# A change to a kernel

A Trainium2 kernel in raw Bass. Each change is traced through the code before it is run; then its result is given, and at the end why.

## The inputs

From the reference program:

~~~python
kernel_name = 'mk_recurrent_d1_jaxref_r4_9cc255'
~~~

The reference program's inputs, by name, type and shape:

~~~text
L0_attn_u: float32 [8, 1024, 256]
L0_attn_D: float32 [256]
L0_attn_Lambda_re: float32 [64]
L0_attn_Lambda_im: float32 [64]
L0_attn_log_dt: float32 [256]
L0_attn_W_re: float32 [256, 64]
L0_attn_W_im: float32 [256, 64]
L0_ffn_w_gate: float32 [704, 256]
L0_ffn_w_up: float32 [704, 256]
L0_ffn_w_down: float32 [256, 704]
~~~

## The kernel

This version passes the check below. Parts that the changes do not touch are left out, as marked.

~~~python
from contextlib import ExitStack
import numpy as np
import concourse.bass as bass
from concourse import mybir
F32 = mybir.dt.float32
F16 = mybir.dt.float16
BF16 = mybir.dt.bfloat16
U32 = mybir.dt.uint32
ALU = mybir.AluOpType
ACT = mybir.ActivationFunctionType
AX_X = mybir.AxisListType.X
AX_XY = mybir.AxisListType.XY
RMAX = bass.bass_isa.ReduceOp.max
P = 128
SEQS, LSEQ, H = 8, 1024, 256
NT = SEQS * LSEQ // P
NP = NT // 2
BPS = LSEQ // P
TAPS = 128
NS = 64
I = 704
BLK = 16
NB = I // BLK
XB = H // BLK
KT = H // P
NC = 2 * (NB + XB)
RT = (I + P - 1) // P
NC11 = 2 * I // P
JO, JI = 8, 2
C4 = 4
NQ = H // C4
G8 = 8
EPS = 1e-5
TINY = 1e-12
SHRINK = 1.0 + 2.0 ** -22
XS = 2.0 ** 11
CS = 2.0 ** 8
MAGIC = 1.5 * 2.0 ** 23
SQ = 0.15625 * 2.0 ** 22
C0 = 1.375 * 2.0 ** 22
EXPONENT = 0x7F800000
class Steps:
    def __init__(self, eng, sem):
        self.eng, self.sem, self.n = eng, sem, 0
    def mark(self, ins):
        ins.then_inc(self.sem, 1)
        self.n = self.n + 1
        return ins
    def settle(self, upto=None):
        self.eng.wait_ge(self.sem, self.n if upto is None else upto)
def after(eng, sem, value):
    if not isinstance(value, int) or value > 0:
        eng.wait_ge(sem, value)
def build(nc, u, u_rev, D, Lre, Lim, logdt, Wre, Wim, wg, wu, wd, out):
    kpad = nc.dram_tensor("kpad", (H, 2, 3 * P), F16)
# ... lines 56 to 58 left out
    with ExitStack() as ctx:
        ctx.enter_context(nc.allow_non_contiguous_dma(reason="a small load of D"))
        def sb(name, shape, dt):
            return ctx.enter_context(nc.sbuf_tensor(name, shape, dt))
        def sem(name):
            return ctx.enter_context(nc.semaphore(name))
        xh = sb("xh", [P, NQ, 2, NT, C4], F16)
        gbuf = sb("gbuf", [P, NT, H], F32)
# ... lines 67 to 72 left out
        con = sb("con", [P, 8], F32)
# ... lines 74 to 76 left out
        def carve(words):
            used[0] += words
            assert used[0] <= 14336
            return work[:, used[0] - words:used[0]]
# ... lines 81 to 85 left out
        LATE = used[0]
# ... lines 87 to 94 left out
        by_blk = [v.rearrange("p (c k) -> p c k", k=BLK) for v in vb]
        d_bf, r_f16 = (rbuf.bitcast(dt).rearrange("p (c k) -> p c k", k=BLK) for dt in (BF16, F16))
        su = [0]
        def small(words):
            su[0] += words
            assert su[0] <= 864
            return sm[:, su[0] - words:su[0]]
        HB, XH = slice(0, 2 * NB), slice(2 * NB, NC)
        bm, s_, rs, fl = (small(NC) for _ in range(4))
        shi = small(NC).bitcast(BF16).rearrange("p (c i) -> p c i", i=JI)
        slo = small(NC).bitcast(F16).rearrange("p (c i) -> p c i", i=JI)
        mt, p2, ti = small(2), small(2), small(2)
        gsc = [small(2) for _ in range(2)]
        rs_c, nm_c = small(NT), small(NT)
        fin = [carved.rearrange("p (t h) -> p t h", t=4) for carved in (xT_words, xhl_words)]
        ps = ctx.enter_context(nc.psum_tensor("ps", [P, 4096], F32))
        p_gu = ps[:, 0:2 * I]
        p_hT = ps[:, 1536:1536 + I].bitcast(F16).rearrange("p (c t) -> p c t", c=NC11)
        p_hT2 = ps[:, 0:I].bitcast(F16).rearrange("p (c t) -> p c t", c=NC11)
        p_dn2 = ps[:, 3072:3072 + H]
        p_dn = ps[:, 2560:3072].rearrange("p (t h) -> p t h", t=2)
        p_cv = ps[:, 3072:3584].rearrange("p (c t) -> p c t", c=G8)
        p_xT = ps[:, 3584:4096].bitcast(F16).rearrange("p (t c k) -> p t c k", t=2, c=4)
        yv = xh[:, :, :, :, :].rearrange("p q a t c -> p (q a t c)").bitcast(F32).rearrange(
            "p (q t c) -> p q t c", q=NQ, t=NT)
        def by_four(tiles):
            return tiles.rearrange("p t (q c) -> p t q c", c=C4)
        def x_part(part, g):
            return xh[:, :, part, bass.ds(g * 4, 4), :].rearrange("p q t c -> p t q c")
        s_small = sem("s_small")
# ... lines 125 to 129 left out
        dve_n = sem("dve_n")
# ... lines 131 to 172 left out
        nm_ok = sem("nm_ok")
        fl_ok = sem("fl_ok")
        ln_ok = sem("ln_ok")
        a_xs = sem("a_xs")
        a_hi = sem("a_hi")
        a_lv = sem("a_lv")
        x_in = [sem(f"x_in{i}") for i in range(2)]
        x_n = sem("x_n")
        x_r = sem("x_r")
        x_hl = sem("x_hl")
        x_tp = sem("x_tp")
        x_tc = sem("x_tc")
        t_in = [sem(f"t_in{i}") for i in range(2)]
        cv_h = sem("cv_h")
        cv_e = sem("cv_e")
        gu_p = sem("gu_p")
        sg_a = sem("sg_a")
        h_v = sem("h_v")
        v_v = sem("v_v")
        sq_a = sem("sq_a")
        p2_v = sem("p2_v")
        gs_a = sem("gs_a")
        s_v = sem("s_v")
        sh_a = sem("sh_a")
        hl_v = sem("hl_v")
        hT_p = sem("hT_p")
        hT_a = sem("hT_a")
        dn_p = sem("dn_p")
        g_a = sem("g_a")
        f_in = [sem(f"f_in{i}") for i in range(2)]
        f_p = sem("f_p")
# ... lines 204 to 206 left out
        RW = RT * H
        WW = 2 * RW + 2 * I
        scr, late = [0], [LATE - 1024]
        def scratch(words):
            scr[0] += words
            assert scr[0] <= LATE - 1024
            return work[:, scr[0] - words:scr[0]]
        def lasting(words):
            late[0] += words
            assert late[0] <= LATE
            return work[:, late[0] - words:late[0]]
# ... lines 218 to 237 left out
        mxi, mxo, mp2, minv = (lasting(4) for _ in range(4))
# ... lines 239 to 250 left out
        W_MATS = ((0, nbk), (nbk, 2 * nbk), (2 * nbk, WW // BLK))
        W_COLS = (slice(0, RW), slice(RW, 2 * RW), slice(2 * RW, WW))
# ... lines 253 to 259 left out
        def by_block(words, b0, b1):
            sc = wrs[:, b0:b1].rearrange("p (b k) -> p b k", k=1).to_broadcast([P, b1 - b0, BLK])
            return words.rearrange("p (b k) -> p b k", k=BLK), sc
        def part_of(cols, out, part, width, scale):
            q = r_f16[:, cols, :].rearrange("p (t b) k -> p t (b k)", b=width // BLK)
            o = out[:, :, part * width:(part + 1) * width]
            sc = scale[:, cols, :].rearrange("p c (o i) -> p c o i", o=1)
            return q, o, sc.to_broadcast([P, cols.stop - cols.start, JO, JI])
        def columns(x, ch):
            return slice(0 if ch else 2 * NB, NC if x else 2 * NB)
        def pieces(x, ch):
            c = columns(x, ch)
            if not ch:
                return [c]
            middle = NC // 2 if x else NB
            return [slice(0, middle), slice(middle, c.stop)]
        def pieces_before(it):
            return 2 * it + 1 if not isinstance(it, int) or it > 0 else it + 2
        C_GATE, C_FLOOR, C_DOWN, C_CONV, C_ROUND = range(5)
# ... lines 279 to 288 left out
        NF = NT // 4
        S_CONV, S_OUT = NP // 4, NP // 4 * 3
        PEEL = 4
        FIRST = (NP - 2 - S_OUT) * 2 + 2
        @block.sync
        def _(sp):
            def load_x(p, par):
                after(sp, x_r, p - 1)
                sp.dma_start(xin[1 - par], u_t[:, bass.ds(p * 2, 2), :]).then_inc(x_in[par], 16)
# ... lines 298 to 324 left out
            def store_filter():
                sp.wait_ge(k_split, 2)
                for part, src in enumerate((kh, kl)):
                    for a in range(8):
                        sp.dma_start(
                            bass.AP(kpad, part * 3 * P + P - 1 + 16 * a, [[16 * 6 * P, 16], [6 * P, 16], [1, 16]]),
                            src[16 * a:16 * a + 16, :].rearrange("p (g b) -> p g b", b=16)).then_inc(k_dram, 16)
            def load_t(n, par):
                after(sp, cv_h, n - 1)
                sp.dma_start(tpl[par], bass.AP(kpad, n * (4 * 6 * P), [[1, P], [3 * P, 8], [1, 2 * P]])
                             ).then_inc(t_in[par], 16)
            def final_in(n, par):
                sp.dma_start(fin[par], u_t[:, bass.ds(n * 4, 4), :]).then_inc(f_in[par], 16)
            def final_out(n, par):
                sp.wait_ge(f_m[par], n // 2 * 16 + 16)
                sp.dma_start(out_t[:, 4 * n:4 * n + 4, :], gbuf[:, 4 * n:4 * n + 4, :]).then_inc(f_out, 16)
# ... lines 341 to 363 left out
            for it in range(S_OUT, NP - 1):
# ... lines 365 to 367 left out
                if it == NP - 2:
                    sp.wait_ge(x_tp, NP)
                    final_in(FIRST + 1, 1)
                    sp.wait_ge(gu_p, NT)
                    final_in(FIRST, 0)
                for par in range(2):
                    final_out(n + par, par)
            for n, (par, t0, t1) in enumerate(((0, 0, 4), (1, 0, 3), (1, 3, 4))):
                sp.wait_ge(f_l, n + 1)
                tile = 4 * (FIRST + par)
                sp.dma_start(out_t[:, tile + t0:tile + t1, :], fin[par][:, t0:t1, :]).then_inc(f_out, 16)
            sp.wait_ge(f_out, 16 * (FIRST + 3))
        @block.gpsimd
        def _(pool):
            own = Steps(pool, pool_n)
            nc.gpsimd.memset(dk, 0.0).then_inc(s_const, 1)
            for t in (id16[:], id32):
                own.mark(nc.gpsimd.memset(t, 0.0))
                own.settle()
                own.mark(nc.gpsimd.affine_select(out=t, in_=t, compare_op=ALU.not_equal, fill=1.0, base=0,
                                                 pattern=[[-1, P]], channel_multiplier=1))
            own.mark(nc.gpsimd.memset(flip, 0.0))
            own.settle()
            own.mark(nc.gpsimd.affine_select(out=flip, in_=flip, compare_op=ALU.not_equal, fill=1.0, base=1 - P,
                                             pattern=[[1, P]], channel_multiplier=1))
            nc.gpsimd.memset(zero, 0.0).then_inc(k_zero, 1)
            pool.wait_ge(k_zero, 1)
            def final(n, par):
                pool.wait_ge(g_a, n * 4 + 4)
                pool.wait_ge(cv_e, H // G8)
                gc = by_four(gbuf[:, 4 * n:4 * n + 4, :])
                yc = yv[:, :, 4 * n:4 * n + 4, :].rearrange("p q t c -> p t q c")
                nc.gpsimd.tensor_tensor(gc, gc, yc, ALU.mult).then_inc(f_p, 1)
                pool.wait_ge(f_p, n + 1)
                after(pool, f_m[par], n // 2 * 16)
                nc.gpsimd.dma_start(gbuf[:, 4 * n:4 * n + 4, :], u_t[:, 4 * n:4 * n + 4, :], accum_op=ALU.add
                                    ).then_inc(f_m[par], 16)
            pool.wait_ge(w_blk, 1)
            for words, b0, b1 in ((w_gu, 0, 2 * nbk), (w_dn, 2 * nbk, WW // BLK)):
                q, sc = by_block(words, b0, b1)
                nc.gpsimd.tensor_tensor(q, q, sc, ALU.mult).then_inc(w_v, 1)
            pool.wait_ge(w_max, 1)
            nc.gpsimd.partition_all_reduce(mxo[:, 0:3], mxi[:, 0:3], P, RMAX).then_inc(w_all, 1)
            pool.wait_ge(k_wt, 1)
            pool.wait_ge(k_sin, 4)
            for m in range(2):
                rows = uu[:, 16 + 8 * m:24 + 8 * m, :]
                own.mark(nc.gpsimd.tensor_tensor(rows, rows, wt[:, m, :].rearrange("p (o h) -> p o h", o=1)
                                                 .to_broadcast([P, 8, H]), ALU.mult))
            own.settle()
            nc.gpsimd.tensor_tensor(uu[:, 16:24, :], uu[:, 16:24, :], uu[:, 24:32, :], ALU.add).then_inc(k_aw, 1)
            for n, cols in enumerate((slice(0, RW), slice(2 * RW, WW))):
                pool.wait_ge(w_e, n + 1)
                own.mark(nc.gpsimd.tensor_tensor(wraw[:, cols], we[n], wraw[:, cols], ALU.subtract))
                own.settle()
                nc.gpsimd.tensor_tensor(wraw[:, cols], we[n], wraw[:, cols], ALU.subtract).then_inc(w_rp, 1)
            pool.wait_ge(k_af, 1)
            nc.gpsimd.memset(sd_lo[:, :, I:RT * P], 0.0).then_inc(w_pad, 1)
            pool.wait_ge(w_sc, 1)
            pool.wait_ge(w_rp, 2)
            q, sc = by_block(w_dn, 2 * nbk, WW // BLK)
            nc.gpsimd.tensor_tensor(q, q, sc, ALU.mult).then_inc(w_d, 1)
            pool.wait_ge(k_max, 1)
            nc.gpsimd.partition_all_reduce(mxo[:, 3:4], mxi[:, 3:4], P, RMAX).then_inc(k_all, 1)
            for n in range(FIRST):
                final(n, n % 2)
        @block.scalar
        def _(act):
            def a_scale(g):
                for t in range(4):
                    tile = gbuf[:, bass.ds(g * 4 + t, 1), :].rearrange("p o h -> p (o h)")
                    ins = nc.scalar.activation(tile, tile, ACT.Identity, scale=rs_c[:, bass.ds(g * 4 + t, 1)],
                                               bias=nm_c[:, bass.ds(g * 4 + t, 1)])
                ins.then_inc(a_xs, 1)
            def a_high(g, count):
                act.wait_ge(a_xs, count)
                act.wait_ge(k_max, 1)
                nc.scalar.activation(x_part(0, g), by_four(gbuf[:, bass.ds(g * 4, 4), :]), ACT.Copy).then_inc(a_hi, 1)
            def x_norm(p, par):
                act.wait_ge(x_in[par], (p - par) * 8 + 16)
                for t in range(2):
                    tile = xin[1 - par][:, t, :]
                    ins = nc.scalar.activation(tile, tile, ACT.Identity, scale=rstd[:, bass.ds(p * 2 + t, 1)],
                                               bias=nmr[:, bass.ds(p * 2 + t, 1)])
                ins.then_inc(x_n, 1)
            def x_copy(p, par):
                act.wait_ge(x_tp, p + 1)
                after(act, gu_p, p * 2 - 2)
                nc.scalar.copy(xT[par], p_xT).then_inc(x_tc, 1)
            def h_copy(n, par, src=p_hT):
                act.wait_ge(hT_p, n + 1)
                after(act, dn_p, n - 1)
                nc.scalar.copy(hT[par], src).then_inc(hT_a, 1)
            def silu_gate(m):
                act.wait_ge(gu_p, m + 1)
                after(act, h_v, m)
                nc.scalar.activation(sg, p_gu[:, 0:I], ACT.Silu, scale=con[:, C_GATE:C_GATE + 1]).then_inc(sg_a, 1)
            def silu_out(n, t, par, src=None):
                act.wait_ge(dn_p, n + 1)
                nc.scalar.activation(gbuf[:, bass.ds(n, 1), :].rearrange("p o h -> p (o h)"),
                                     p_dn[:, t, :] if src is None else src, ACT.Silu,
                                     scale=gsc[par][:, t:t + 1]).then_inc(g_a, 1)
            def square(it, pp, x, ch):
                after(act, hl_v, it - 1)
                after(act, x_hl, it * 2 + 4 if x else 2 * NP)
                for n, c in enumerate(pieces(x, ch)):
                    act.wait_ge(v_v, pieces_before(it) + (n + 1))
                    nc.scalar.activation(d_bf[:, c], by_blk[pp][:, c], ACT.Square,
                                         scale=float(SQ ** 0.5)).then_inc(sq_a, 1)
            def down_scale(p, par):
                act.wait_ge(p2_v, p + 1)
                after(act, g_a, p * 2 - 2)
                nc.scalar.activation(gsc[par], p2, ACT.Copy, scale=con[:, C_DOWN:C_DOWN + 1]).then_inc(gs_a, 1)
            def scale_hi(it, x, ch):
                cols = columns(x, ch)
                act.wait_ge(s_v, it + 3)
                after(act, x_hl, it * 2 + 4 if x else 2 * NP)
                after(act, hl_v, it - 1)
                s2 = s_[:, cols].rearrange("p (c i) -> p c i", i=1).to_broadcast([P, cols.stop - cols.start, JI])
                nc.scalar.activation(shi[:, cols, :], s2, ACT.Copy, scale=XS).then_inc(sh_a, 1)
            def y_copy(c8):
                act.wait_ge(cv_h, c8 * 2 + 2)
                nc.scalar.activation(yv[:, bass.ds(c8 * 2, 2), :, :],
                                     p_cv.rearrange("p (a c) t -> p a t c", a=2), ACT.Copy,
                                     scale=con[:, C_CONV:C_CONV + 1]).then_inc(cv_e, 1)
            def step(it, par, x, xt, xn, gu, ch, td, a2=False, cv=False):
                if td:
                    h_copy(it * 2 - 4, 0)
                if a2:
                    a_scale(it * 2)
                if gu:
                    silu_gate(it * 2)
                square(it, 1 - par, x, ch)
                if ch:
                    down_scale(it - 1, 1 - par)
                if gu:
                    scale_hi(it, x, ch)
                if td:
                    if a2:
                        act.wait_ge(a_lv, it * 2 - 2)
                    silu_out(it * 2 - 4, 0, par)
                if cv:
                    y_copy(it * 2 - 2 * S_CONV)
                if td:
                    h_copy(it * 2 - 3, 1)
                if a2:
                    a_high(it * 2, it + (NT // 8 + 1))
                    a_high(it * 2 + 1, it + (NT // 8 + 1))
                if gu:
                    silu_gate(it * 2 + 1)
                if xt:
                    x_copy(it + 1, 1 - par)
                if xn:
                    x_norm(it + 3, 1 - par)
                if td:
                    silu_out(it * 2 - 3, 1, par)
                if cv:
                    y_copy(it * 2 - 2 * S_CONV + 1)
            act.wait_ge(s_small, 16 * 5)
            nc.scalar.activation(dt, dt, ACT.Exp).then_inc(k_exp, 1)
            nc.scalar.activation(lre, lre, ACT.Exp).then_inc(k_exp, 1)
            act.wait_ge(k_log, 1)
            for r in range(8):
                ins = nc.scalar.activation(uu[:, 24 + r, :], ang, ACT.Identity, scale=float(16 * r), bias=phi[:, 2:3])
            ins.then_inc(k_row4, 1)
            for i in range(4):
                act.wait_ge(*((k_row, i + 1) if i < 3 else (k_row4, 1)))
                nc.scalar.activation(kk[:, 8 * i:8 * i + 8, :], uu[:, 8 * i:8 * i + 8, :], ACT.Identity,
                                     bias=phi[:, 3:4]).then_inc(k_turn, 1)
# ... lines 537 to 541 left out
            for r, m in rows:
                nc.scalar.activation(kk[:, r, :], lgm, ACT.Exp, scale=float(m)).then_inc(k_sin, 1)
            act.wait_ge(w_v, 2)
            for d, cols in zip(w_d16, W_COLS):
                nc.scalar.activation(d, wraw[:, cols], ACT.Square, scale=float(SQ ** 0.5)).then_inc(w_sq, 1)
            act.wait_ge(w_sq, 3)
            for n, d in enumerate((w_d16[0], w_d16[2])):
# ... lines 549 to 565 left out
            def weights_out(n0, n1):
                for n in range(n0, n1, 2):
                    act.wait_ge(w_tr, n + 1)
                    src, dst = w_out[n]
                    nc.scalar.copy(dst, src).then_inc(w_ca, 1)
# ... lines 571 to 603 left out
        def _(dve):
            own = Steps(dve, dve_n)
            V = nc.vector
            def a_low(g):
                dve.wait_ge(a_hi, g + 1)
                V.tensor_tensor(x_part(1, g), by_four(gbuf[:, bass.ds(g * 4, 4), :]), x_part(0, g), ALU.subtract
                                ).then_inc(a_lv, 1)
            def scales(it, pp, x, ch):
                cols = columns(x, ch)
                if x:
                    dve.wait_ge(x_n, it + 3)
                if ch:
                    dve.wait_ge(h_v, it * 2)
                own.mark(V.tensor_reduce(bm[:, cols], by_blk[pp][:, cols], AX_X, ALU.max,
                                         apply_absolute_value=True))
                after(dve, sh_a, it)
                own.settle()
                own.mark(V.scalar_tensor_tensor(rs[:, cols], bm[:, cols], SHRINK / 6.0, fl[:, cols], ALU.mult, ALU.max))
                rs_done = own.n
                ins = V.scalar_tensor_tensor(s_[:, cols], bm[:, cols], 1.0 / 6.0, fl[:, cols], ALU.mult, ALU.max)
                own.mark(ins) if ch else ins.then_inc(s_v, 1)
                own.settle(rs_done)
                own.mark(V.reciprocal(rs[:, cols], rs[:, cols]))
            def inverse(pp, x, ch):
                own.settle()
                for c in pieces(x, ch):
                    v = by_blk[pp][:, c]
                    sc = rs[:, c].rearrange("p (c k) -> p c k", k=1).to_broadcast([P, c.stop - c.start, BLK])
                    V.tensor_tensor(v, v, sc, ALU.mult).then_inc(v_v, 1)
            def h_largest(it):
                own.settle()
                after(dve, gs_a, it - 1)
                own.mark(V.tensor_reduce(mt, s_[:, HB].rearrange("p (t b) -> p t b", t=2), AX_X, ALU.max))
                own.settle()
                V.tensor_scalar(p2.bitcast(U32), mt.bitcast(U32), EXPONENT, None, ALU.bitwise_and).then_inc(p2_v, 1)
            def h_normalise(it):
                dve.wait_ge(p2_v, it)
                own.mark(V.reciprocal(ti, p2))
                own.settle()
                sh = s_[:, HB].rearrange("p (t b) -> p t b", t=2)
                return V.tensor_tensor(sh, sh, ti.rearrange("p (t o) -> p t o", o=1).to_broadcast([P, 2, NB]), ALU.mult)
            def twice(cols):
                return s_[:, cols].rearrange("p (c i) -> p c i", i=1).to_broadcast([P, cols.stop - cols.start, JI])
            def scale_hi(cols):
                own.settle()
                own.mark(V.tensor_scalar(shi[:, cols, :], twice(cols), XS, None, ALU.mult))
                own.settle()
            def scale_lo(cols):
                own.mark(V.scalar_tensor_tensor(slo[:, cols, :], twice(cols), XS, shi[:, cols, :], ALU.mult, ALU.subtract))
            def round_a(it, pp, n, c):
                dve.wait_ge(sq_a, pieces_before(it) + (n + 1))
                v = by_blk[pp][:, c]
                own.mark(V.scalar_tensor_tensor(v, d_bf[:, c], C0, v, ALU.add, ALU.subtract))
            def round_b(pp, c, seen):
                own.settle(seen)
                return V.scalar_tensor_tensor(r_f16[:, c], d_bf[:, c], C0, by_blk[pp][:, c], ALU.add, ALU.subtract)
            def x_parts(p, par):
                dve.wait_ge(x_r, p + 1)
                after(dve, x_tp, p - 1)
                for part, scale in enumerate((shi, slo)):
                    q, o, sc = part_of(XH, xhl[par], part, H, scale)
                    V.tensor_tensor(o, q, sc, ALU.mult).then_inc(x_hl, 1)
            def x_first(p):
                scales(p - 2, 1 - p, True, False)
                inverse(1 - p, True, False)
            def x_second(p):
                dve.wait_ge(s_v, p + 1)
                scale_hi(XH)
                scale_lo(XH)
                round_a(p - 2, 1 - p, 0, XH)
                round_b(1 - p, XH, own.n).then_inc(x_r, 1)
                own.settle()
            def h_mult(m, t, par):
                dve.wait_ge(sg_a, m + 1)
                V.tensor_tensor(vb[par][:, I * t:I * t + I], sg, p_gu[:, I:2 * I], ALU.mult).then_inc(h_v, 1)
            def h_parts(p, par, only=(0, 1)):
                own.settle()
                after(dve, hT_p, p * 2 - 2)
                t0, t1 = only[0], only[-1] + 1
                for part, scale in enumerate((shi, slo)):
                    q, o, sc = part_of(slice(NB * t0, NB * t1), hilo[par][:, t0:t1], part, I, scale)
                    ins = V.tensor_tensor(o, q, sc, ALU.mult)
                    own.mark(ins) if part == 0 else ins.then_inc(hl_v, 1)
            own.mark(V.memset(fl[:, XH], TINY))
            own.mark(V.memset(fl[:, HB], 0.0))
# ... lines 689 to 727 left out
            def statistics(i):
                dve.wait_ge(s_xa[i], 16)
                for t in range(NT // 4 * i, NT // 4 * (i + 1)):
                    own.mark(V.bn_stats(stt[:, t * 6:t * 6 + 6], gbuf[:, t, :]))
# ... lines 732 to 742 left out
            own.settle()
            V.tensor_tensor(va, va, rq, ALU.add).then_inc(v_ok, 1)
            def powers(cols):
                own.mark(V.tensor_scalar(mxo[:, cols], mxo[:, cols], 1e-30, None, ALU.max))
                own.settle()
                own.mark(V.tensor_scalar(mp2[:, cols].bitcast(U32), mxo[:, cols].bitcast(U32), EXPONENT, None,
                                         ALU.bitwise_and))
                own.settle()
                own.mark(V.reciprocal(minv[:, cols], mp2[:, cols]))
            dve.wait_ge(w_all, 1)
            dve.wait_ge(w_max, 1)
            powers(slice(0, 3))
            own.mark(V.tensor_scalar(con[:, C_GATE:C_GATE + 1], mp2[:, 0:1], XS ** -2, None, ALU.mult))
            own.settle()
            own.mark(V.tensor_scalar(con[:, C_FLOOR:C_FLOOR + 1], minv[:, 1:2], TINY * XS ** 2, None, ALU.mult))
            own.mark(V.tensor_scalar(con[:, C_DOWN:C_DOWN + 1], mp2[:, 1:2], mp2[:, 2:3], XS ** -4, ALU.mult, ALU.mult))
            dve.wait_ge(w_v, 2)
            for m, (a, b) in enumerate(W_MATS):
                ins = V.tensor_scalar(wrs[:, a:b], wbm[:, a:b], minv[:, m:m + 1], XS, ALU.mult, ALU.mult)
                own.mark(ins) if m < 2 else ins.then_inc(w_sc, 1)
            dve.wait_ge(q_ok, 1)
            own.mark(V.reciprocal(rq, sq0))
# ... lines 765 to 776 left out
            dve.wait_ge(rn_ok, 1)
            V.tensor_scalar(nm_c, rn_r[:, NT:2 * NT], CS, None, ALU.mult).then_inc(nm_ok, 1)
            dve.wait_ge(fl_ok, 1)
            own.mark(V.tensor_copy(rstd[:], ps[:, 0:NT]))
            V.tensor_copy(nmr[:], ps[:, NT:2 * NT]).then_inc(ln_ok, 1)
            dve.wait_ge(k_aw, 1)
            a1 = uu[:, 16:24, :]
# ... lines 784 to 810 left out
            for m, (lo, src, hi) in enumerate(((gu_lo[0], wraw[:, W_COLS[0]], gu_hi[0]),
                                               (gu_lo[1], wraw[:, W_COLS[1]], gu_hi[1]),
                                               (dn_lo, dn_src, dn_hi[0]))):
                dve.wait_ge(w_h, m + 1)
                V.tensor_tensor(lo, src, hi, ALU.subtract).then_inc(w_lo, 1)
                if m == 0:
                    x_first(1)
            def weights_out(n0, n1):
                for n in range(n0, n1, 2):
                    dve.wait_ge(w_tr, n + 1)
                    src, dst = w_out[n]
                    V.tensor_copy(dst, src).then_inc(w_cp, 1)
            weights_out(0, 8)
            x_second(1)
# ... lines 825 to 828 left out
            def split_filter():
                dve.wait_ge(k_all, 1)
                powers(slice(3, 4))
                own.settle()
                V.tensor_scalar(con[:, C_CONV:C_CONV + 1], mp2[:, 3:4], 1.0 / (XS * CS), None, ALU.mult).then_inc(con_ok, 1)
                own.mark(V.tensor_scalar(kt, kt, minv[:, 3:4], XS, ALU.mult, ALU.mult))
                own.settle()
                V.tensor_copy(kh, kt).then_inc(k_split, 1)
                dve.wait_ge(k_split, 1)
                V.tensor_tensor(kl, kt, kh, ALU.subtract).then_inc(k_split, 1)
            def step(it, par, x, gu, ch, a2=False):
                pp = 1 - par
                cols, parted = columns(x, ch), pieces(x, ch)
                scales(it, pp, x, ch)
                inverse(pp, x, ch)
                if ch:
                    h_largest(it)
                if gu:
                    h_mult(it * 2, 0, par)
                if ch:
                    h_normalise(it).then_inc(s_v, 1)
                for n, c in enumerate(parted):
                    round_a(it, pp, n, c)
                dve.wait_ge(s_v, it + 3)
                dve.wait_ge(sh_a, it + 1)
                scale_lo(cols)
                last = round_b(pp, cols, own.n - 1)
                if x:
                    last.then_inc(x_r, 1)
                else:
                    own.mark(last)
                if ch:
                    if x:
                        dve.wait_ge(x_r, it + 3)
                    h_parts(it - 1, pp)
                if x:
                    own.settle()
                    x_parts(it + 2, par)
                if a2:
                    a_low(it * 2)
                    a_low(it * 2 + 1)
                if gu:
                    h_mult(it * 2 + 1, 1, par)
            own.mark(V.tensor_scalar(fl[:, HB], fl[:, HB], con[:, C_FLOOR:C_FLOOR + 1], None, ALU.add))
            own.settle()
            dve.wait_ge(k_free, 4)
# ... lines 875 to 879 left out
            own.settle()
            V.tensor_reduce(mxi[:, 3:4], kt, AX_X, ALU.max, apply_absolute_value=True).then_inc(k_max, 1)
            for it in range(PEEL):
                start = own.n
# ... lines 884 to 887 left out
            def loop(s0, s1, a2):
                start = own.n
                with dve.Fori(0, (s1 - s0) // 2) as q:
                    for par in range(2):
                        own.n = q * (2 * per_step) + (start + par * per_step)
                        step(q * 2 + (s0 + par), par, True, True, True, a2)
                own.n = start + per_step * (s1 - s0)
# ... lines 895 to 919 left out
        def _(pe):
            T = nc.tensor
# ... lines 922 to 932 left out
            for g in range(16):
                last = T.matmul(ps[:, 256 * g:256 * g + 256],
                                amat[:, :, g], fmat[:, :, g], start=True, stop=True)
                if g % 4 == 3:
                    last.then_inc(k_mm, 1)
            pe.wait_ge(k_free, 4)
            for n in range(8):
                mat, part, k = n // 4, n // 2 % 2, n % 2
                pe.wait_ge((w_h, w_lo)[part], mat + 1)
                src = (st_hi, st_lo)[part].rearrange("p (m t k c) -> p m t k c", m=2, t=RT, k=KT)
                dst = ps[:, 512 * n:512 * n + I // 2].bitcast(F16)
                for t in range(RT):
                    w = min(P, I - t * P)
                    last = T.transpose(dst[:, t * P:t * P + w], src[0:w, mat, t, k, :], id16[0:w, 0:w])
                last.then_inc(w_tr, 1)
            pe.wait_ge(w_pad, 1)
            for n in range(5):
                sem_out, count = (w_ca, n // 2 + 1) if n % 2 else (w_cp, n // 2 + 1)
                pe.wait_ge(sem_out, count)
                pe.wait_ge(*((w_h, 4) if n < 3 else (w_lo, 3)))
                src, c0, chunks = (sd_hi, 4 * n, NC11) if n < 3 else (sd_lo, 4 * (n - 3), RT)
                dst = ps[:, 512 * n:512 * n + 512].bitcast(F16).rearrange("p (c h) -> p c h", h=H)
                for c in range(c0, min(c0 + 4, chunks)):
                    for t in range(2):
                        last = T.transpose(dst[:, c - c0, t * P:t * P + P], src[:, t, c * P:c * P + P], id16[:])
                last.then_inc(w_tr, 1)
            pe.wait_ge(w_cp, 7)
            pe.wait_ge(w_ca, 6)
            def x_transpose(p, par):
                pe.wait_ge(x_hl, p * 2 + 2)
                after(pe, x_tc, p)
                for t in range(2):
                    for c in range(4):
                        last = T.transpose(p_xT[:, t, c, :], xhl[par][:, t, c * P:c * P + P], id16[:])
                last.then_inc(x_tp, 1)
            def gate_up(m, t, par, first):
                if first is not None:
                    pe.wait_ge(x_tc, first)
                after(pe, h_v, m)
                spans = [(0, 512), (512, 1024), (1024, 2 * I)]
                todo = [(0, 0), (0, 1), (1, 0), (1, 1), (2, 0), (3, 0)]
                for n, (c, part) in enumerate(todo):
                    for a, b in spans:
                        last = T.matmul(p_gu[:, a:b], xT[par][:, t, c, :], wgu[:, part, c % 2, a:b],
                                        start=(n == 0), stop=(n == len(todo) - 1))
                last.then_inc(gu_p, 1)
            def h_transpose(n, t, par, dst=p_hT):
                after(pe, hT_a, n if dst is p_hT else n - 1)
                for c in range(NC11):
                    last = T.transpose(dst[:, c, :], hilo[par][:, t, c * P:c * P + P], id16[:])
                last.then_inc(hT_p, 1)
            def down(n, t, dst=None):
                dst = p_dn[:, t, :] if dst is None else dst
                pe.wait_ge(hT_a, n + 1)
                if dst is not p_dn2:
                    after(pe, g_a, n - 1)
                for c in range(NC11):
                    T.matmul(dst, hT[t][:, c, :], wdh[:, c, :], start=(c == 0), stop=False)
                for c in range(RT):
                    last = T.matmul(dst, hT[t][:, c, :], wdl[:, c, :], start=False, stop=(c == RT - 1))
                last.then_inc(dn_p, 1)
            def conv(c8, half):
                pe.wait_ge(t_in[half], c8 * 16 + 16)
                if half == 0:
                    after(pe, cv_e, c8)
                for c in range(4):
                    col = xh[:, bass.ds(c8 * 2 + half, 1), :, :, c].rearrange("p q a t -> p (q a) t")
                    dst = p_cv[:, 4 * half + c, :]
                    dst1 = dst.rearrange("p (s b) -> p s b", b=BPS)[:, :, 1:BPS]
                    for n, (tp, xp) in enumerate(((0, 0), (0, 1), (1, 0))):
                        T.matmul(dst, tpl[half][:, 2 * c + tp, 0:P], col[:, xp, :],
                                 start=(n == 0), stop=False)
                    for n, (tp, xp) in enumerate(((0, 0), (0, 1), (1, 0))):
                        before = col[:, xp, :].rearrange("p (s b) -> p s b", b=BPS)[:, :, 0:BPS - 1]
                        last = T.matmul(dst1, tpl[half][:, 2 * c + tp, P:2 * P], before, start=False, stop=(n == 2))
                last.then_inc(cv_h, 1)
            def step(it, par, x, gu, td, cv=False):
                if td:
                    pe.wait_ge(hl_v, it - 1)
                    h_transpose(it * 2 - 4, 0, par)
                if gu:
                    gate_up(it * 2, 0, par, it + 1)
                if td:
                    down(it * 2 - 4, 0)
                if cv:
                    pe.wait_ge(a_lv, NT // 4)
                    conv(it * 2 - 2 * S_CONV, 0)
                    conv(it * 2 - 2 * S_CONV, 1)
                if td:
                    h_transpose(it * 2 - 3, 1, par)
                if x:
                    x_transpose(it + 1, 1 - par)
                if gu:
                    gate_up(it * 2 + 1, 1, par, None)
                if td:
                    down(it * 2 - 3, 1)
                if cv:
                    conv(it * 2 - 2 * S_CONV + 1, 0)
                    conv(it * 2 - 2 * S_CONV + 1, 1)
# ... lines 1032 to 1046 left out
            for t in range(2):
                pe.wait_ge(hl_v, NP + t)
                h_transpose(NT - 2 + t, t, 1, (p_hT, p_hT2)[t])
            for t in range(2):
                down(NT - 2 + t, t, (None, p_dn2)[t])
_INS = ["L0_attn_u", "L0_attn_D", "L0_attn_Lambda_re", "L0_attn_Lambda_im", "L0_attn_log_dt", "L0_attn_W_re",
        "L0_attn_W_im", "L0_ffn_w_gate", "L0_ffn_w_up", "L0_ffn_w_down"]
def kernel(**inputs):
# ... lines 1055 to 1061 left out
    for name in _INS:
        a = arrays[name]
        args.append(nc.dram_tensor(name, a.shape, mybir.dt.from_np(a.dtype), kind="ExternalInput").ap())
    arrays["u_rev"] = rev
    args.insert(1, nc.dram_tensor("u_rev", rev.shape, F32, kind="ExternalInput").ap())
    out = nc.dram_tensor("out", (SEQS, LSEQ, H), F32, kind="ExternalOutput").ap()
# ... lines 1068 to 1071 left out
~~~

## The check

Each version is built for the chip and then run in the instruction-level simulator with its race detector on. The run must end, and the outputs must be finite and agree with the reference within bounds. A version can fail by a data race, a semaphore race, a deadlock, NaN or inf, wrong values, a read of memory that it has not written, or a refusal by the build. The simulator fills memory that was never written with NaN and refuses most reads of bytes that still belong to an earlier tile.

## Change 1, to the kernel above

~~~diff
--- before.py
+++ after.py
@@ -6,6 +6,7 @@
 F16 = mybir.dt.float16
 BF16 = mybir.dt.bfloat16
 U32 = mybir.dt.uint32
+I32 = mybir.dt.int32
 ALU = mybir.AluOpType
 ACT = mybir.ActivationFunctionType
 AX_X = mybir.AxisListType.X
@@ -39,6 +40,8 @@
 SQ = 0.15625 * 2.0 ** 22
 C0 = 1.375 * 2.0 ** 22
 EXPONENT = 0x7F800000
+EXP1 = 2.0 ** 23
+HALF_Q = H // C4 // 2
 class Steps:
     def __init__(self, eng, sem):
         self.eng, self.sem, self.n = eng, sem, 0
@@ -101,9 +104,10 @@
             return sm[:, su[0] - words:su[0]]
         HB, XH = slice(0, 2 * NB), slice(2 * NB, NC)
         bm, s_, rs, fl = (small(NC) for _ in range(4))
+        b6 = rs
         shi = small(NC).bitcast(BF16).rearrange("p (c i) -> p c i", i=JI)
         slo = small(NC).bitcast(F16).rearrange("p (c i) -> p c i", i=JI)
-        mt, p2, ti = small(2), small(2), small(2)
+        mt, p2, ti, ei = small(2), small(2), small(2), small(2)
         gsc = [small(2) for _ in range(2)]
         rs_c, nm_c = small(NT), small(NT)
         fin = [carved.rearrange("p (t h) -> p t h", t=4) for carved in (xT_words, xhl_words)]
@@ -114,7 +118,8 @@
         p_dn2 = ps[:, 3072:3072 + H]
         p_dn = ps[:, 2560:3072].rearrange("p (t h) -> p t h", t=2)
         p_cv = ps[:, 3072:3584].rearrange("p (c t) -> p c t", c=G8)
-        p_xT = ps[:, 3584:4096].bitcast(F16).rearrange("p (t c k) -> p t c k", t=2, c=4)
+        rs_p = ps[:, 3584:3584 + NC]
+        p_xT = ps[:, 1536:2048].bitcast(F16).rearrange("p (t c k) -> p t c k", t=2, c=4)
         yv = xh[:, :, :, :, :].rearrange("p q a t c -> p (q a t c)").bitcast(F32).rearrange(
             "p (q t c) -> p q t c", q=NQ, t=NT)
         def by_four(tiles):
@@ -176,6 +181,7 @@
         a_xs = sem("a_xs")
         a_hi = sem("a_hi")
         a_lv = sem("a_lv")
+        a_lp = sem("a_lp")
         x_in = [sem(f"x_in{i}") for i in range(2)]
         x_n = sem("x_n")
         x_r = sem("x_r")
@@ -192,8 +198,8 @@
         sq_a = sem("sq_a")
         p2_v = sem("p2_v")
         gs_a = sem("gs_a")
-        s_v = sem("s_v")
-        sh_a = sem("sh_a")
+        b6_v = sem("b6_v")
+        tb_p = sem("tb_p")
         hl_v = sem("hl_v")
         hT_p = sem("hT_p")
         hT_a = sem("hT_a")
@@ -392,13 +398,44 @@
                                              pattern=[[1, P]], channel_multiplier=1))
             nc.gpsimd.memset(zero, 0.0).then_inc(k_zero, 1)
             pool.wait_ge(k_zero, 1)
-            def final(n, par):
+            def tables(it, x, ch):
+                cols = columns(x, ch)
+                pool.wait_ge(b6_v, it + 1)
+                after(pool, hl_v, it - 1)
+                pool.wait_ge(x_hl, it * 2 + 4 if x else 2 * NP)
+                if ch:
+                    own.mark(nc.gpsimd.tensor_scalar(ei.bitcast(I32), mt.bitcast(I32), 1.0 / EXP1, None, ALU.mult))
+                if x:
+                    own.mark(nc.gpsimd.tensor_scalar(s_[:, XH], b6[:, XH], XS, None, ALU.mult))
+                if ch:
+                    own.settle()
+                    own.mark(nc.gpsimd.tensor_scalar(ti.bitcast(I32), ei.bitcast(I32), -EXP1, (254 + 11) * EXP1,
+                                                     ALU.mult, ALU.add))
+                    own.settle()
+                    own.mark(nc.gpsimd.tensor_tensor(
+                        s_[:, HB].rearrange("p (t b) -> p t b", t=2), b6[:, HB].rearrange("p (t b) -> p t b", t=2),
+                        ti.rearrange("p (t o) -> p t o", o=1).to_broadcast([P, 2, NB]), ALU.mult))
+                own.settle()
+                s2 = s_[:, cols].rearrange("p (c i) -> p c i", i=1).to_broadcast([P, cols.stop - cols.start, JI])
+                own.mark(nc.gpsimd.tensor_copy(shi[:, cols, :], s2))
+                own.settle()
+                nc.gpsimd.tensor_tensor(slo[:, cols, :], s2, shi[:, cols, :], ALU.subtract).then_inc(tb_p, 1)
+                if ch:
+                    after(pool, gs_a, it - 1)
+                    nc.gpsimd.tensor_scalar(p2.bitcast(I32), ei.bitcast(I32), EXP1, None, ALU.mult).then_inc(p2_v, 1)
+            def a_low(g):
+                pool.wait_ge(a_hi, g + 1)
+                nc.gpsimd.tensor_tensor(x_part(1, g), by_four(gbuf[:, 4 * g:4 * g + 4, :]), x_part(0, g), ALU.subtract
+                                        ).then_inc(a_lp, 1)
+            def gated(n, half):
+                q0 = HALF_Q * half
                 pool.wait_ge(g_a, n * 4 + 4)
-                pool.wait_ge(cv_e, H // G8)
-                gc = by_four(gbuf[:, 4 * n:4 * n + 4, :])
-                yc = yv[:, :, 4 * n:4 * n + 4, :].rearrange("p q t c -> p t q c")
+                pool.wait_ge(cv_e, H // G8 // 2 * (half + 1))
+                gc = by_four(gbuf[:, 4 * n:4 * n + 4, :])[:, :, q0:q0 + HALF_Q, :]
+                yc = yv[:, q0:q0 + HALF_Q, 4 * n:4 * n + 4, :].rearrange("p q t c -> p t q c")
                 nc.gpsimd.tensor_tensor(gc, gc, yc, ALU.mult).then_inc(f_p, 1)
-                pool.wait_ge(f_p, n + 1)
+            def add_input(n, par, products):
+                pool.wait_ge(f_p, products)
                 after(pool, f_m[par], n // 2 * 16)
                 nc.gpsimd.dma_start(gbuf[:, 4 * n:4 * n + 4, :], u_t[:, 4 * n:4 * n + 4, :], accum_op=ALU.add
                                     ).then_inc(f_m[par], 16)
@@ -429,8 +466,31 @@
             nc.gpsimd.tensor_tensor(q, q, sc, ALU.mult).then_inc(w_d, 1)
             pool.wait_ge(k_max, 1)
             nc.gpsimd.partition_all_reduce(mxo[:, 3:4], mxi[:, 3:4], P, RMAX).then_inc(k_all, 1)
-            for n in range(FIRST):
-                final(n, n % 2)
+            todo = [(n, half) for half in range(2) for n in range(FIRST)]
+            made = 0
+            for it in range(NP):
+                tables(it, it < NP - 2, it >= 1)
+                if it < NP - 2:
+                    pool.wait_ge(x_hl, 2 * (it + 3))
+                else:
+                    pool.wait_ge(hl_v, it)
+                if it < S_CONV:
+                    pool.wait_ge(a_lv, it + 1)
+                    a_low(it * 2)
+                ready = [] if it < S_CONV + 8 else [
+                    (n, half) for n, half in todo
+                    if 4 * n + 3 <= it * 2 - 5 and (half == 0 or it >= S_OUT) and (half == 0 or (n, 0) not in todo)]
+                for n, half in sorted(ready, key=lambda job: (-job[1], job[0]))[0:2 if it < S_OUT else 3]:
+                    gated(n, half)
+                    todo.remove((n, half))
+                    made += 1
+                    if half:
+                        add_input(n, n % 2, made)
+            for n, half in sorted(todo):
+                gated(n, half)
+                made += 1
+                if half:
+                    add_input(n, n % 2, made)
         @block.scalar
         def _(act):
             def a_scale(g):
@@ -478,13 +538,6 @@
                 act.wait_ge(p2_v, p + 1)
                 after(act, g_a, p * 2 - 2)
                 nc.scalar.activation(gsc[par], p2, ACT.Copy, scale=con[:, C_DOWN:C_DOWN + 1]).then_inc(gs_a, 1)
-            def scale_hi(it, x, ch):
-                cols = columns(x, ch)
-                act.wait_ge(s_v, it + 3)
-                after(act, x_hl, it * 2 + 4 if x else 2 * NP)
-                after(act, hl_v, it - 1)
-                s2 = s_[:, cols].rearrange("p (c i) -> p c i", i=1).to_broadcast([P, cols.stop - cols.start, JI])
-                nc.scalar.activation(shi[:, cols, :], s2, ACT.Copy, scale=XS).then_inc(sh_a, 1)
             def y_copy(c8):
                 act.wait_ge(cv_h, c8 * 2 + 2)
                 nc.scalar.activation(yv[:, bass.ds(c8 * 2, 2), :, :],
@@ -497,14 +550,17 @@
                     a_scale(it * 2)
                 if gu:
                     silu_gate(it * 2)
+                if xt:
+                    x_copy(it + 1, 1 - par)
                 square(it, 1 - par, x, ch)
                 if ch:
                     down_scale(it - 1, 1 - par)
-                if gu:
-                    scale_hi(it, x, ch)
+                if xn:
+                    x_norm(it + 3, 1 - par)
                 if td:
                     if a2:
-                        act.wait_ge(a_lv, it * 2 - 2)
+                        act.wait_ge(a_lv, it - 1)
+                        act.wait_ge(a_lp, it - 1)
                     silu_out(it * 2 - 4, 0, par)
                 if cv:
                     y_copy(it * 2 - 2 * S_CONV)
@@ -515,10 +571,6 @@
                     a_high(it * 2 + 1, it + (NT // 8 + 1))
                 if gu:
                     silu_gate(it * 2 + 1)
-                if xt:
-                    x_copy(it + 1, 1 - par)
-                if xn:
-                    x_norm(it + 3, 1 - par)
                 if td:
                     silu_out(it * 2 - 3, 1, par)
                 if cv:
@@ -616,15 +668,29 @@
                     dve.wait_ge(h_v, it * 2)
                 own.mark(V.tensor_reduce(bm[:, cols], by_blk[pp][:, cols], AX_X, ALU.max,
                                          apply_absolute_value=True))
-                after(dve, sh_a, it)
-                own.settle()
-                own.mark(V.scalar_tensor_tensor(rs[:, cols], bm[:, cols], SHRINK / 6.0, fl[:, cols], ALU.mult, ALU.max))
-                rs_done = own.n
-                ins = V.scalar_tensor_tensor(s_[:, cols], bm[:, cols], 1.0 / 6.0, fl[:, cols], ALU.mult, ALU.max)
-                own.mark(ins) if ch else ins.then_inc(s_v, 1)
-                own.settle(rs_done)
-                own.mark(V.reciprocal(rs[:, cols], rs[:, cols]))
-            def inverse(pp, x, ch):
+                own.settle()
+                own.mark(V.scalar_tensor_tensor(s_[:, cols], bm[:, cols], SHRINK / 6.0, fl[:, cols], ALU.mult, ALU.max))
+                own.settle()
+                own.mark(V.reciprocal(rs[:, cols], s_[:, cols]))
+            def scales_and_largest(it, pp, x, ch):
+                cols = columns(x, ch)
+                if x:
+                    dve.wait_ge(x_n, it + 3)
+                if ch:
+                    dve.wait_ge(h_v, it * 2)
+                own.mark(V.tensor_reduce(bm[:, cols], by_blk[pp][:, cols], AX_X, ALU.max,
+                                         apply_absolute_value=True))
+                own.settle()
+                ins = V.scalar_tensor_tensor(b6[:, cols], bm[:, cols], SHRINK / 6.0, fl[:, cols], ALU.mult, ALU.max)
+                if ch:
+                    own.mark(ins)
+                    own.settle()
+                    V.tensor_reduce(mt, b6[:, HB].rearrange("p (t b) -> p t b", t=2), AX_X, ALU.max).then_inc(b6_v, 1)
+                else:
+                    ins.then_inc(b6_v, 1)
+                    dve.wait_ge(b6_v, it + 1)
+                own.mark(V.reciprocal(rs_p[:, cols], b6[:, cols]))
+            def inverse(pp, x, ch, rs=rs):
                 own.settle()
                 for c in pieces(x, ch):
                     v = by_blk[pp][:, c]
@@ -667,7 +733,6 @@
                 scales(p - 2, 1 - p, True, False)
                 inverse(1 - p, True, False)
             def x_second(p):
-                dve.wait_ge(s_v, p + 1)
                 scale_hi(XH)
                 scale_lo(XH)
                 round_a(p - 2, 1 - p, 0, XH)
@@ -752,10 +817,10 @@
             dve.wait_ge(w_all, 1)
             dve.wait_ge(w_max, 1)
             powers(slice(0, 3))
-            own.mark(V.tensor_scalar(con[:, C_GATE:C_GATE + 1], mp2[:, 0:1], XS ** -2, None, ALU.mult))
-            own.settle()
-            own.mark(V.tensor_scalar(con[:, C_FLOOR:C_FLOOR + 1], minv[:, 1:2], TINY * XS ** 2, None, ALU.mult))
-            own.mark(V.tensor_scalar(con[:, C_DOWN:C_DOWN + 1], mp2[:, 1:2], mp2[:, 2:3], XS ** -4, ALU.mult, ALU.mult))
+            own.mark(V.tensor_scalar(con[:, C_GATE:C_GATE + 1], mp2[:, 0:1], XS ** -2 / SHRINK, None, ALU.mult))
+            own.settle()
+            own.mark(V.tensor_scalar(con[:, C_FLOOR:C_FLOOR + 1], minv[:, 1:2], TINY * XS ** 2 * SHRINK, None, ALU.mult))
+            own.mark(V.tensor_scalar(con[:, C_DOWN:C_DOWN + 1], mp2[:, 1:2], mp2[:, 2:3], (XS * XS * SHRINK) ** -2, ALU.mult, ALU.mult))
             dve.wait_ge(w_v, 2)
             for m, (a, b) in enumerate(W_MATS):
                 ins = V.tensor_scalar(wrs[:, a:b], wbm[:, a:b], minv[:, m:m + 1], XS, ALU.mult, ALU.mult)
@@ -839,20 +904,14 @@
             def step(it, par, x, gu, ch, a2=False):
                 pp = 1 - par
                 cols, parted = columns(x, ch), pieces(x, ch)
-                scales(it, pp, x, ch)
-                inverse(pp, x, ch)
-                if ch:
-                    h_largest(it)
+                scales_and_largest(it, pp, x, ch)
+                inverse(pp, x, ch, rs_p)
                 if gu:
                     h_mult(it * 2, 0, par)
-                if ch:
-                    h_normalise(it).then_inc(s_v, 1)
                 for n, c in enumerate(parted):
                     round_a(it, pp, n, c)
-                dve.wait_ge(s_v, it + 3)
-                dve.wait_ge(sh_a, it + 1)
-                scale_lo(cols)
-                last = round_b(pp, cols, own.n - 1)
+                last = round_b(pp, cols, own.n)
+                dve.wait_ge(tb_p, it + 1)
                 if x:
                     last.then_inc(x_r, 1)
                 else:
@@ -865,7 +924,6 @@
                     own.settle()
                     x_parts(it + 2, par)
                 if a2:
-                    a_low(it * 2)
                     a_low(it * 2 + 1)
                 if gu:
                     h_mult(it * 2 + 1, 1, par)
@@ -961,6 +1019,7 @@
             def x_transpose(p, par):
                 pe.wait_ge(x_hl, p * 2 + 2)
                 after(pe, x_tc, p)
+                after(pe, hT_a, p * 2 - 5)
                 for t in range(2):
                     for c in range(4):
                         last = T.transpose(p_xT[:, t, c, :], xhl[par][:, t, c * P:c * P + P], id16[:])
@@ -976,8 +1035,10 @@
                         last = T.matmul(p_gu[:, a:b], xT[par][:, t, c, :], wgu[:, part, c % 2, a:b],
                                         start=(n == 0), stop=(n == len(todo) - 1))
                 last.then_inc(gu_p, 1)
-            def h_transpose(n, t, par, dst=p_hT):
+            def h_transpose(n, t, par, dst=p_hT, copied=None):
                 after(pe, hT_a, n if dst is p_hT else n - 1)
+                if copied is not None:
+                    pe.wait_ge(x_tc, copied)
                 for c in range(NC11):
                     last = T.transpose(dst[:, c, :], hilo[par][:, t, c * P:c * P + P], id16[:])
                 last.then_inc(hT_p, 1)
@@ -1012,16 +1073,17 @@
                     h_transpose(it * 2 - 4, 0, par)
                 if gu:
                     gate_up(it * 2, 0, par, it + 1)
+                if x:
+                    x_transpose(it + 1, 1 - par)
                 if td:
                     down(it * 2 - 4, 0)
                 if cv:
-                    pe.wait_ge(a_lv, NT // 4)
+                    pe.wait_ge(a_lv, NT // 8)
+                    pe.wait_ge(a_lp, NT // 8)
                     conv(it * 2 - 2 * S_CONV, 0)
                     conv(it * 2 - 2 * S_CONV, 1)
                 if td:
-                    h_transpose(it * 2 - 3, 1, par)
-                if x:
-                    x_transpose(it + 1, 1 - par)
+                    h_transpose(it * 2 - 3, 1, par, copied=it + 2 if x else None)
                 if gu:
                     gate_up(it * 2 + 1, 1, par, None)
                 if td:
~~~

### Trace

1. The hunks in order.
- Constants: `I32`, `EXP1`, `HALF_Q`.
- `b6 = rs` is an alias, and `ei` adds two words of `sm`.
- `rs_p` takes PSUM bank 7 (3584 to 3703). `p_xT` moves from bank 7 to bank 3 (1536 to 2047), which `p_hT` also uses.
- Semaphores: `a_lp`, `b6_v`, `tb_p` come in; `s_v`, `sh_a` go out.
- GpSimd: `tables`, `a_low`, `gated`, `add_input` and a 32-trip loop.
- ScalarE: `scale_hi` goes, `x_copy` and `x_norm` move up, and the `a_lv` wait changes.
- VectorE: `scales` is rewritten, `scales_and_largest` is new, `inverse` takes `rs`, `x_second` loses a wait, constants gain `SHRINK`, `step` is shorter, and one `a_low` goes.
- TensorE: `x_transpose` waits on `hT_a`, `h_transpose` can wait on `x_tc`, `x_transpose` moves up, and the conv waits change.

2. Space. NC = 2·(44+16) = 120. Four arrays take 480 words and `shi`, `slo` 240, giving 720. Four pairs add 8, `gsc` 4, and `rs_c`, `nm_c` 128. The sum is 860, and `assert su[0] <= 864` holds.

3. Legality. `V.reciprocal(rs_p...)` writes fp32 to PSUM. `inverse` multiplies SBUF `v` by PSUM `rs_p`, so there is one tensor input from PSUM, as the PSUM page of the Trainium skill requires. Every compute operand of the new GpSimd code is SBUF: `mt`, `ei`, `ti`, `p2`, `b6`, `s_`, `shi`, `slo`, `xh`, `gbuf`.

4. Integer arithmetic. `ei` is mt's bits divided by 2^23, so it is e or e+1 depending on rounding. `ti` has bits (265−ei)·2^23, which is 2^11/2^(ei−127), and `p2` has bits ei·2^23, which is 2^(ei−127). Both come from the same `ei`, so either rounding cancels. Products of small integers with 2^23 are exact in fp32. The scaled ratio stays below 4096 and fits fp16. The removed 1/6 against SHRINK/6 is a factor 1+2^-22, taken back in `C_GATE` and `C_DOWN`.

5. Does VectorE overwrite `b6` or `mt` while GpSimd reads them? `b6_v` reaches it+1 at step it: with `ch`, the `mt` reduction carries it after `own.settle()` on `b6`. GpSimd reads both before `tb_p` reaches it+1, and VectorE has `dve.wait_ge(tb_p, it + 1)` in step it, before the next reduction. That line closes it.

6. `shi`, `slo`. Trip 0 waits x_hl 4, met by `x_parts` 0 and 1, whose reads are then finished. Trip 10 waits hl_v 9 and x_hl 24; step 9 gives hl_v 9 and `x_parts(11)` gives 24. Trip 30 waits x_hl 64 = 2·NP, and trip 31 waits hl_v 30. VectorE multiplies by the tables only after tb_p. The old wait on `s_v` in `x_second` guarded a local write, and `scale_hi` there begins with `own.settle()`.

7. `p2` and `ei`. Trip it of `tables` brings p2_v to it, and `down_scale(it-1)` waits exactly it. GpSimd rewrites `p2` after gs_a it−1. Could `ei` of trip it+1 be written while the `p2` instruction reads it? Trip it+1 needs b6_v it+2, which follows h_v 2it+2, hence sg_a from a ScalarE instruction behind `down_scale`, which waited on p2_v. Ordered. The last pair, it = 32, uses VectorE's `h_largest(32)`, which waits gs_a 31; its call is left out.

8. Bank 3. Can `x_transpose(it+1)` write while ScalarE copies `p_hT`? It waits hT_a ≥ 2(it+1)−5 = 2it−3, the count of `h_copy(2it-4)`. At it=2 the value is 1; at it=1 it is −1 and is skipped, with no h copy yet. `h_transpose(2it-3)` waits x_tc it+2, which `x_copy(it+1)` supplies.

9. The first `h_transpose(0)` in step 2 has no `copied`, and step 1 issued `x_transpose(2)`. Is x_tc 3 implied? TensorE waits hl_v 1 first. VectorE's `h_parts(0)` follows `round_a(1)`, which waits sq_a from `square(1)`, and ScalarE now issues `x_copy(2)` ahead of it on a strict FIFO. So the read of bank 3 is over. For it=31, `gate_up(62)` waited x_tc 32 before `h_transpose(59)`; `h_transpose(58)` is covered by step 30's copied = 32.

10. Bank 7. In the loop only VectorE touches it; `p_cv` is bank 6 and `p_dn` bank 5. Before the loop, weight transpose n=7 wrote bank 7, and an odd n is signalled through `w_ca`, a ScalarE copy. VectorE's first `rs_p` write in step 0 stands behind `dve.wait_ge(x_n, it + 3)` = 3, an increment from ScalarE. Whether `x_norm(2)` is issued after that copy lies in left-out lines 571 to 603, and no printed line shows it out of order. For bank 3 the closing lines are printed: `pe.wait_ge(w_cp, 7)` and `pe.wait_ge(w_ca, 6)` precede `x_transpose`.

11. Could the new order deadlock? In step it TensorE needs hl_v it−1, hT_a 2it−4, h_v 2it, x_tc it+1 and x_hl 2it+4. All come from step it−1. ScalarE's `x_copy(it+1)` needs that transpose and gu_p 2it. `x_transpose` needs `h_copy(2it-4)`, first in ScalarE's step. `down_scale` needs `tables(it)`, which needs b6_v it+1, and VectorE posts that before it waits on ScalarE's square. `x_norm(it+3)` needs a load gated by x_r it+2, from step it−1. No cycle.

12. `a_low`. VectorE takes odd groups and GpSimd even ones, eight each over it 0..7. Conv waits `NT // 8` = 8 on both. GpSimd waits a_lv it+1, then a_hi 2it+1, both from step it. ScalarE at it=7 waits 6 on each, covering groups 0 to 11, while tiles 10 and 11 lie in group 2.

13. `gated`. Half 0 needs cv_e 16: c8 = 0..15 fills q 0..31 by the end of step 15, and jobs start at it=16. Half 1 needs 32, reached in step 23, and starts at 24. Readiness `4n+3 <= 2it-5` means silu_out of step it−1. At it=16, n=0,1; at it=24, half 1 of n=0,1,2, each with half 0 done; (13,0) falls at 30 and (13,1) at 31. `made` counts every product, so `add_input` waits for both halves. DMAs go out in rising n, so n//2·16 on `f_m[par]` is met.

14. Sync waits for `final_out(0)` and `(1)` in its trip 24, while GpSimd trip 24 needs x_hl 54, hence x block 26. Its load has to be issued before; the load lines of that loop are left out. `x_norm(it+3)` belongs to step it, and a load placed ahead of the stores in the trip, or one trip earlier, forms no cycle.

15. Counters on VectorE. `round_b(pp, cols, own.n)` waits both `round_a` marks. `rs_p` is rewritten only after the prior `v_v` was seen through sq_a. The derivation of `per_step` is left out.

16. Weighing. No fault follows from printed lines. The riskiest new access is the shared bank 3, closed by `after(pe, hT_a, p * 2 - 5)`, by `pe.wait_ge(x_tc, copied)` and by the order of `x_copy` before `square`. Next is the first `rs_p` write in bank 7, which rests on a left-out order. The forecast is a pass, with a data race as the alternative.

Verdict before the run: it passes the check (chance of passing: 79 in 100).

### Result

The version passed the check. It also gave the right result on a Trainium2 chip.

## Why change 1 passed

A near version failed with a data race:

~~~text
PsumBankConflict: PSUM bank conflict (core 0): DVE WRITE(ps) and the earlier PE WRITE(ps) both use PSUM bank 2, partitions 0-31, and nothing orders them: the earlier instruction is PE instruction #129 and engine DVE is only synchronized with PE instructions through #103.
Prior Instruction I-3244 :  PE Matmult out=[dt.float32@ps_set+1024:[[4096, 128], [1, 384]]] in=[dt.float16@wgu_set+2432:[[5632, 128], [1, 384]], dt.float16@work_set+25984:[[28672, 128], [1, 128]]] start_tensor_calc=False stop_tensor_calc=True tile_size=(128, 128) tile_position=(0, 0)  update:S[gu_p]++1
[cut]
~~~

From that version to this one:

~~~diff
--- before.py
+++ after.py
@@ -114,5 +114,4 @@
         ps = ctx.enter_context(nc.psum_tensor("ps", [P, 4096], F32))
         p_gu = ps[:, 0:2 * I]
-        rs_p = ps[:, 2 * I:2 * I + NC]
         p_hT = ps[:, 1536:1536 + I].bitcast(F16).rearrange("p (c t) -> p c t", c=NC11)
         p_hT2 = ps[:, 0:I].bitcast(F16).rearrange("p (c t) -> p c t", c=NC11)
@@ -120,5 +119,6 @@
         p_dn = ps[:, 2560:3072].rearrange("p (t h) -> p t h", t=2)
         p_cv = ps[:, 3072:3584].rearrange("p (c t) -> p c t", c=G8)
-        p_xT = ps[:, 3584:4096].bitcast(F16).rearrange("p (t c k) -> p t c k", t=2, c=4)
+        rs_p = ps[:, 3584:3584 + NC]
+        p_xT = ps[:, 1536:2048].bitcast(F16).rearrange("p (t c k) -> p t c k", t=2, c=4)
         yv = xh[:, :, :, :, :].rearrange("p q a t c -> p (q a t c)").bitcast(F32).rearrange(
             "p (q t c) -> p q t c", q=NQ, t=NT)
@@ -551,4 +551,6 @@
                 if gu:
                     silu_gate(it * 2)
+                if xt:
+                    x_copy(it + 1, 1 - par)
                 square(it, 1 - par, x, ch)
                 if ch:
@@ -570,6 +572,4 @@
                 if gu:
                     silu_gate(it * 2 + 1)
-                if xt:
-                    x_copy(it + 1, 1 - par)
                 if td:
                     silu_out(it * 2 - 3, 1, par)
@@ -1020,4 +1020,5 @@
                 pe.wait_ge(x_hl, p * 2 + 2)
                 after(pe, x_tc, p)
+                after(pe, hT_a, p * 2 - 5)
                 for t in range(2):
                     for c in range(4):
@@ -1035,6 +1036,8 @@
                                         start=(n == 0), stop=(n == len(todo) - 1))
                 last.then_inc(gu_p, 1)
-            def h_transpose(n, t, par, dst=p_hT):
+            def h_transpose(n, t, par, dst=p_hT, copied=None):
                 after(pe, hT_a, n if dst is p_hT else n - 1)
+                if copied is not None:
+                    pe.wait_ge(x_tc, copied)
                 for c in range(NC11):
                     last = T.transpose(dst[:, c, :], hilo[par][:, t, c * P:c * P + P], id16[:])
@@ -1071,4 +1074,6 @@
                 if gu:
                     gate_up(it * 2, 0, par, it + 1)
+                if x:
+                    x_transpose(it + 1, 1 - par)
                 if td:
                     down(it * 2 - 4, 0)
@@ -1079,7 +1084,5 @@
                     conv(it * 2 - 2 * S_CONV, 1)
                 if td:
-                    h_transpose(it * 2 - 3, 1, par)
-                if x:
-                    x_transpose(it + 1, 1 - par)
+                    h_transpose(it * 2 - 3, 1, par, copied=it + 2 if x else None)
                 if gu:
                     gate_up(it * 2 + 1, 1, par, None)
~~~

The rule comes from the PSUM page and the message: two engines may not touch one bank and 32-partition quadrant unordered, even at different columns.

In the near version `rs_p = ps[:, 2 * I:2 * I + NC]` took columns 1408 to 1527, in bank 2 (1024 to 1535). The message's matmul updates `gu_p` and writes 1024 to 1407, the last span of `p_gu`. VectorE's write is likely `V.reciprocal(rs_p[:, cols], b6[:, cols])`; the message names only a DVE write to `ps`. VectorE was synchronised with PE only through #103, while the matmul is #129.

Here `rs_p = ps[:, 3584:3584 + NC]` lies in bank 7. Among the printed loop accesses, only VectorE uses that bank.

`p_xT` therefore moves to bank 3, shared with `p_hT`, and that is the easiest place to break. `after(pe, hT_a, p * 2 - 5)` holds x transposes until `h_copy(2it-4)` is done. `pe.wait_ge(x_tc, copied)` holds the second h transpose until `x_copy(it+1)` is done. `x_copy` before `square`, reached through `sq_a` and `hl_v`, protects the first h transpose of step 2, since step 1 has no `copied` wait; in later steps an earlier step's `copied` wait already covers it. `x_copy` must also stand before `h_copy(it * 2 - 3, 1)` on ScalarE, or that copy would wait for an h transpose that itself waits for `x_copy`. Removing any of these is not run.

The trace in hindsight. The forecast was right. Steps 8 to 10 decided it: they checked bank 3 in both directions and found bank 7 used by VectorE alone in the loop. The recounts hold: 860 words, `x_hl` 24 at trip 10, `FIRST` 14, and (13,0) at trip 30. Step 10 left open whether `x_norm(2)` follows the weight copy from bank 7. Step 14 rested on unseen load lines, step 7 on an unseen call, and step 15 left `per_step` unseen. The pass settles these doubts for the simulator, and the right result was also obtained on the chip.

To carry over. When a vector operand moves into PSUM, check which other engines use its whole bank and quadrants, not just its columns. If another buffer is moved to free that bank, check the waits in both directions in the bank it now shares.
